# Transformer layer: causal rotary attention, then routed low-rank feed-forward

A Trainium2 kernel in raw Bass, and a series of changes to it. Each change is traced through the code, then its result is given.

The kernel runs one layer over 2048 rows of 128 features, cutting the queries into six `PIECES` and the scores into `UNITS`, each for one group of four heads. `pe` writes scores into three two-bank slots of `ps`, `act` exponentiates them, `pool` masks diagonal units, and `values` accumulates each group in `po`, which `dve` evacuates `LAG` = 5 units later. Projections and the feed-forward are cut into `JOBS` pinned to units by `PLACES`; their matmuls share the single bank `pm`, apart from four that use the spare slot of `ps`. `job_full` tells `dve` that a product is complete, and `job_fed` tells `pe` that its input is written or its bank has been read. Finishes 0 to 3 pass through "A" to "F" inside the unit loop, and the last two tiles go through `end_of_chunk`.

## The inputs

The reference program's inputs, by name, type and shape:

~~~text
L0_attn_x: float32 [1, 2048, 128]
L0_attn_w_qkv: float32 [128, 384]
L0_attn_w_out: float32 [128, 128]
L0_ffn_base_W: float32 [128, 128]
L0_ffn_base_b: float32 [128]
L0_ffn_shared_A: float32 [16, 128]
L0_ffn_shared_B: float32 [128, 16]
L0_ffn_routed_A: float32 [6, 16, 128]
L0_ffn_routed_B: float32 [6, 128, 16]
L0_ffn_router_W: float32 [6, 128]
L0_ffn_router_b: float32 [6]
~~~

## The kernel

This version passes the check below. Parts that the changes do not touch are left out, as marked.

~~~python
from contextlib import ExitStack
import concourse.bass as bass
import numpy as np
from concourse import mybir
F32 = mybir.dt.float32
BF16 = mybir.dt.bfloat16
I32 = mybir.dt.int32
ALU = mybir.AluOpType
ACT = mybir.ActivationFunctionType
AX = mybir.AxisListType
P = 128
S = 2048
D = 128
H = 16
DH = D // H
NP = H // 2
HALF = NP * DH // 2
CH = 512
NC = S // CH
HALF_CH = CH // 2
TC = CH // P
NT = S // P
GH = 4
NG = H // GH
SQ = 32
TQ = CH // SQ
E, R = 6, 16
RD = R + E * R
SCALE = DH ** -0.5
EPS = 1e-5
BOUND = 60.0
MASKED = -3.0e38
ONE_ONE = float(np.array([0x3F803F80], np.uint32).view(np.float32)[0])
SLOTS = ((0, 0), (0, 1), (1, 0), (1, 1), (0, 2), (2, 0))
SHIFT = len(SLOTS)
SHIFT_ROWS = 3
SPAN = DH
SIDE = P // 2
K_ORDER = sorted((part, slot) for slot, (part, _) in enumerate(SLOTS))
Q_ORDER = sorted((part, slot) for slot, (_, part) in enumerate(SLOTS))
FIRST_BY_SP = (("K", 0), ("K", 1), ("K", 2), ("K", 3), ("K", 4), ("Q", 5))
FIRST_BY_ACT = (("Q", 0), ("Q", 3), ("Q", 4))
FIRST_BY_POOL = (("Q", 1), ("Q", 2), ("K", 5))
SECOND_BY_POOL = (0, 1, 2)
ROOT = 0.375 ** 0.2
NS = 3
NS_SMALL = 2
NPB = 8
LAG = 5
PREPS = ((0, 2), (2, 2), (4, 4), (8, 4), (12, 4))
PIECES = ((0, 2), (2, 2), (4, 4), (8, 4), (12, 2), (14, 2))
FINISHES = ((0, 4), (4, 4), (8, 4), (12, 2), (14, 2))
NPREP, NPIECE, NFINISH = len(PREPS), len(PIECES), len(FINISHES)
NEW_PREP = {next(i for i, (at, n) in enumerate(PIECES) if at + n > t0): p for p, (t0, _) in enumerate(PREPS)}
FINISH_OF = [next(f for f, (t0, n) in enumerate(FINISHES) if t0 <= at < t0 + n) for at, _ in PIECES]
END, END_TILES = FINISHES[-1]
SWAPPED_PREPS = 3
# ... lines 58 to 65 left out
def plan():
    units, blocks = [], []
    for i, (t0, tiles) in enumerate(PIECES):
        for g in range(NG):
# ... lines 70 to 73 left out
            for n, members in enumerate(work):
                mine = list(range(len(units), len(units) + len(members)))
                for kind, kt, pairs in members:
                    units.append(dict(i=i, g=g, kind=kind, kt=kt, pairs=pairs, diagonal=kt >= t0, block=len(blocks)))
                blocks.append(dict(i=i, g=g, units=mine, first=n == 0, last=n == len(work) - 1,
                                   diagonal=any(units[u]["diagonal"] for u in mine)))
    return units, blocks
UNITS, BLOCKS = plan()
MASKS_THROUGH = [sum(u["diagonal"] for u in UNITS[:n + 1]) for n in range(len(UNITS))]
FIRST_UNIT = [next(n for n, u in enumerate(UNITS) if u["i"] == i) for i in range(NPIECE)]
SLOT = [u % NS_SMALL if u < FIRST_UNIT[2] else (u - FIRST_UNIT[2] - 1) % NS for u in range(len(UNITS))]
LAST_IN_SLOT = [next((v for v in range(u - 1, -1, -1) if SLOT[v] == SLOT[u]), None) for u in range(len(UNITS))]
FIRST_IN_SPARE = SLOT.index(NS_SMALL)
NEW_KEYS_UNIT = {next(n for n, u in enumerate(UNITS) if u["i"] == i and u["diagonal"]): p for i, p in NEW_PREP.items()}
def blocks_by_unit():
    due = {}
    for b, block in enumerate(BLOCKS):
        due.setdefault(block["units"][-1] + LAG, []).append(b)
    return due
def pieces(unit_kind):
    return {"full": [(0, 0, CH, 0)],
            "ends": [(0, P, CH - P, 0), (2, CH - P, P, CH - P)],
            "mid": [(0, 2 * P, 2 * P, 0)],
            "wide": [(0, 0, 2 * P, 0)],
            "half": [(0, P, P, 0)]}[unit_kind]
def pair_step(unit_kind):
    return P if unit_kind == "half" else 2 * P
# ... lines 101 to 105 left out
        for dk, q0, n, place in pieces(UNITS[u]["kind"]):
            if len(UNITS[u]["pairs"]) == 2:
                sources = [(u, (j % 2) * CH + (j // 2) * step) for j in range(GH)]
            else:
                sources = [(block["units"][j // 2], (j % 2) * CH + place) for j in range(GH)]
            terms.append((kt + dk, q0, n, sources))
    return terms
FIRST_KEPT = ("Q1", "Q2", "RK", "BD", "B", "K1", "K2")
SECOND = ("Q", "QS", "Q1", "Q2", "K", "KS", "BD", "K1", "B", "K2")
LATER = ("L1", "L2", "L3", "T", "Q", "K", "Q1", "Q2", "BD", "B", "K1", "K2", "V")
FINISH = ("A", "O", "M1", "M2", "M3", "X", "R", "W1", "W2", "U", "F")
PRODUCT_JOBS = ("T", "Q", "QS", "K", "KS", "B", "V", "O", "X", "R", "U", "F")
INPUT_OF = {"T": "L3", "Q": "T", "K": "T", "V": "T", "B": "BD", "O": "A", "X": "M3", "R": "X", "U": "W2", "F": "U"}
READ_BY_ACT = (("T", 2), ("V", 2))
SPARE_BANK = {("Q", 2): 0, ("QS", 2): 1, ("K", 2): 0, ("KS", 2): 1}
LATE_FILLS = ([("Q", 0.0, 2 * TC + t) for t in range(TC)]
              + [("K", ONE_ONE, 3 * TC + t) for t in range(TC)] + [("Q", 0.0, 3 * TC + t) for t in range(TC)])
LATE_FILL_UNITS = range(FIRST_UNIT[2], FIRST_UNIT[2] + len(LATE_FILLS))
FILLS_BY_ACT = (2, 3, 4, 4)
FILLS_BY_POOL = (0, 1, 1 + TC, 1 + 3 * TC)
WARM_O, WARM_X, WARM_R, WARM_U, WARM_F = 8, 7, 2, 14, 2
WARM_START = 16
WARM_BOUND = 6
WARM_FLAG = 4
WARM_KEYS = 3
WARM_UNITS = (2,)
ORDER = (
    [(name, 1) for name in FIRST_KEPT],
    [(name, 2) for name in SECOND],
    [(name, 3) for name in LATER] + [(name, 0) for name in FINISH],
    [(name, 4) for name in LATER] + [(name, 1) for name in FINISH],
    [(name, 2) for name in FINISH],
    [(name, 3) for name in FINISH],
)
PLACES = (
    (0, 0, 0, 0, 2, 2, 3),
    (0, 1, 1, 3, 5, 6, 9, 10, 14, 15),
    (6, 8, 9, 11, 12, 18, 18, 18, 20, 27, 28, 29, 30, 33, 33, 33, 34, 36, 40, 44, 50, 50, 50, 51),
    (3, 3, 6, 8, 10, 16, 16, 17, 20, 26, 30, 32, 33, 35, 38, 38, 39, 41, 46, 51, 54, 55, 60, 68),
    (8, 9, 9, 12, 15, 17, 19, 24, 25, 31, 39),
    (5, 8, 8, 8, 8, 13, 22, 22, 22, 29, 37),
)
SMALL_PRODUCTS = (
    (("T", 2), ("Q", 2), ("B", 1), ("QS", 2)),
    (("V", 2), ("K", 2), ("KS", 2), ("B", 2)),
)
SMALL_PLACES = (
    (2, 4, 4, 7),
    (0, 1, 3, 12),
)
ACT_PLACES = (2, 9)
POOL_STACK_PLACE = 5
def schedule():
    jobs, at = [], {}
    for i, (mine, places) in enumerate(zip(ORDER, PLACES)):
        assert len(mine) == len(places)
        for job, place in zip(mine, places):
            at.setdefault(FIRST_UNIT[i] + place, []).append(len(jobs))
            jobs.append(job)
    return jobs, at
JOBS, JOBS_AT = schedule()
JOB = {job: n for n, job in enumerate(JOBS)}
def products():
    at = {}
    for i, (mine, places) in enumerate(zip(SMALL_PRODUCTS, SMALL_PLACES)):
        for job, place in zip(mine, places):
            at.setdefault(FIRST_UNIT[i] + place, []).append(job)
    for u in sorted(JOBS_AT):
        if u >= FIRST_UNIT[2]:
            at.setdefault(u, []).extend(JOBS[n] for n in JOBS_AT[u] if JOBS[n][0] in PRODUCT_JOBS)
    return at, [job for u in sorted(at) for job in at[u]]
PRODUCTS_AT, PRODUCTS = products()
COPIES_AT = dict(zip(ACT_PLACES, READ_BY_ACT))
FULL = {job: sum(other not in READ_BY_ACT for other in PRODUCTS[:n + 1]) for n, job in enumerate(PRODUCTS)}
def awaited(job):
    name, c = job
    mine = SPARE_BANK.get(job)
    before = [other for other in PRODUCTS[:PRODUCTS.index(job)] if SPARE_BANK.get(other) == mine]
    needs = before[-1:] + ([(INPUT_OF[name], c)] if name in INPUT_OF else [])
    return max((JOB[need] for need in needs if need in JOB), default=None)
AWAITED = {job: awaited(job) for job in PRODUCTS}
SPARE_READ = max(JOB[job] for job in SPARE_BANK)
FEEDS = sorted({n for n in AWAITED.values() if n is not None} | {SPARE_READ})
FED = {n: k + 1 for k, n in enumerate(FEEDS)}
def build(nc, x, w_qkv, rope_c, rope_s, w_out, w_down, w_up, w_base, router_b, ident, head_sum,
          own_side, lower, future, out):
    x_t = x.rearrange("(n p) d -> p n d", p=P)
    out_t = out.rearrange("(n p) d -> p n d", p=P)
    with ExitStack() as ctx:
        def sb(name, shape, dt=F32):
            return ctx.enter_context(nc.sbuf_tensor(name, shape, dt))
        def sem(name):
            return ctx.enter_context(nc.semaphore(name))
        wqkv = sb("wqkv", [P, 5, D])
# ... lines 200 to 228 left out
        mv = sb("mv", [P, 2, TC, 2])
        var = sb("var", [P, 2, TC])
        rstd = sb("rstd", [P, 2, TC])
        sq = sb("sq", [P, 3, TC])
        absmax = sb("absmax", [P, 2])
        kmax = sb("kmax", [P, 1])
        bnd = sb("bnd", [P, 1])
        bmax = sb("bmax", [1, 1])
        flag = sb("flag", [1, NPREP], I32)
        rec = sb("rec", [P, NG, TQ])
        ln = sb("ln", [P, TC, D])
        feat = sb("feat", [P, CH])
        lowT = sb("lowT", [P, TC, D])
        low_rank = sb("low_rank", [P, TC, P])
        lg = sb("lg", [P, TC, E])
        small = sb("small", [P, TC])
        chosen = sb("chosen", [P, TC])
        gate = sb("gate", [P, TC, E])
        above = sb("above", [P, TC, E, E])
        ties = sb("ties", [P, TC, E, E])
        rank = sb("rank", [P, TC, E])
        end_over = sb("end_over", [P, END_TILES, E, E])
        rmax = sb("rmax", [P, TC, H])
        mparts = sb("mparts", [P, TC, 2, SHIFT_ROWS, NP])
        mrest = sb("mrest", [P, TC, H])
        mbf = sb("mbf", [P, TC, H], BF16)
        mrow = sb("mrow", [2 * SHIFT_ROWS * NP, CH], BF16)
        ps = ctx.enter_context(nc.psum_tensor("ps", [P, NS, 2, CH], F32))
        po = ctx.enter_context(nc.psum_tensor("po", [P, CH], F32))
        pm = ctx.enter_context(nc.psum_tensor("pm", [P, CH], F32))
        def first_bank(p, name):
            which = ("Q", "QS", "K", "KS").index(name)
            return ps[:, 2 * p, which // 2, (which % 2) * HALF_CH:(which % 2 + 1) * HALF_CH]
        x_in = [sem(f"x_in{c}") for c in range(NC)]
        rope_in = [sem(f"rope_in{c}") for c in range(NC)]
        ident_in, qkv_in, const_in, ffn_in = sem("ident_in"), sem("qkv_in"), sem("const_in"), sem("ffn_in")
        zeroed = sem("zeroed")
        filled, filled_by_pool = sem("filled"), sem("filled_by_pool")
        ones_set = sem("ones_set")
        warm_ready = sem("warm_ready")
        vec = sem("vec")
        first_rows = sem("first_rows")
        first_turned = sem("first_turned")
# ... lines 272 to 282 left out
        queries_by_pool, queries_by_act = sem("queries_by_pool"), sem("queries_by_act")
        bound_ready = sem("bound_ready")
        bound_full = sem("bound_full")
        moments_ready = sem("moments_ready")
        pool_steps = sem("pool_steps")
        second_rows = sem("second_rows")
        v_ready = sem("v_ready")
        flag_ready = sem("flag_ready")
        job_fed = sem("job_fed")
        job_full = sem("job_full")
        scores_ready = sem("scores_ready")
        exp_ready = sem("exp_ready")
        masked = sem("masked")
        block_done = sem("block_done")
        o_free = sem("o_free")
        logits_ready = sem("logits_ready")
        logits_exp = sem("logits_exp")
        y_ready = sem("y_ready")
        end_turned = sem("end_turned")
        end_summed = sem("end_summed")
        end_rows = sem("end_rows")
        end_rows_turned = sem("end_rows_turned")
        end_input = sem("end_input")
        end_down = sem("end_down")
        end_logits = sem("end_logits")
        end_exp = sem("end_exp")
        end_shared = sem("end_shared")
        end_routed = sem("end_routed")
        end_low_turned = sem("end_low_turned")
        end_low = sem("end_low")
        end_full = sem("end_full")
        stored = sem("stored")
        max_masks = [sem(f"max_masks{p}") for p in range(NPREP)]
        max_scores = [sem(f"max_scores{p}") for p in range(NPREP)]
        max_taken = [sem(f"max_taken{p}") for p in range(NPREP)]
        max_vec = [sem(f"max_vec{p}") for p in range(NPREP)]
        max_rows = [sem(f"max_rows{p}") for p in range(NPREP)]
        max_stacked = [sem(f"max_stacked{p}") for p in range(NPREP)]
        block = ctx.enter_context(nc.Block())
        def columns(p):
            return slice(PREPS[p][0] * P, (PREPS[p][0] + PREPS[p][1]) * P)
        def local(p):
            at = PREPS[p][0] % TC * P
            return slice(at, at + PREPS[p][1] * P)
        def chunk(p):
            return PREPS[p][0] // TC
        def turned_bank(p):
            return (pm, po)[p][:, 0:HALF_CH]
        def at_flag(engine, p):
            engine.wait_ge(flag_ready, p + 1)
            return engine.value_load(flag[0:1, p:p + 1], min_val=0, max_val=1)
# ... lines 334 to 360 left out
        def normal_row(engine, dst, at, t, tile):
            return engine.tensor_scalar(dst, xs[:, tile, :], mv[:, at, t, 0:1], rstd[:, at, t:t + 1],
                                        ALU.subtract, ALU.mult)
        def side(stacked, e):
            return stacked[e * SIDE:(e + 1) * SIDE]
        def key_slot(r, p):
            return kst[r:P:SPAN, :, columns(p)]
        def query_slot(r, p):
            return qst[r:P:SPAN, :, columns(p)]
        def wait_for_fill(engine, p):
            engine.wait_ge(filled, FILLS_BY_ACT[chunk(p)])
            if FILLS_BY_POOL[chunk(p)]:
                engine.wait_ge(filled_by_pool, FILLS_BY_POOL[chunk(p)])
        def wait_for_keys(engine, p):
            by_pool = sum(which == "K" for which, _ in FIRST_BY_POOL) if p == 0 else len(SECOND_BY_POOL) if p == 1 else 0
            engine.wait_ge(keys_in[p], 16 * (len(SLOTS) - by_pool))
            if by_pool:
                engine.wait_ge(keys_by_pool[p], 16 * by_pool)
# ... lines 379 to 386 left out
        def product_bank(name, c):
            spare = SPARE_BANK.get((name, c))
            return pm[:, :] if spare is None else ps[:, NS_SMALL, spare, :]
        def first_stack(engine, start, issues, keys_arrived, queries_arrived):
            engine.wait_ge(filled, 2)
# ... lines 392 to 401 left out
        def _(sp):
            def load_rows(c):
                sp.dma_start(xs[:, c * TC:(c + 1) * TC, :], x_t[:, c * TC:(c + 1) * TC, :]).then_inc(x_in[c], 16)
            def load_rope(c, first=0, last=CH):
                cols = slice(c * CH + first, c * CH + last)
                sp.dma_start(cosT[:, c % 2, first:last], rope_c[:, cols]).then_inc(rope_in[c], 16)
                sp.dma_start(sinT[:, c % 2, first:last], rope_s[:, cols]).then_inc(rope_in[c], 16)
# ... lines 409 to 426 left out
            def store(f):
                t0, nt = FINISHES[f]
                sp.wait_ge(y_ready, f + 1)
                sp.dma_start(out_t[:, t0:t0 + nt, :], xs[:, t0:t0 + nt, :]).then_inc(stored, 16)
# ... lines 431 to 456 left out
            stack_maxima(4)
            for f in range(1, NFINISH - 1):
                store(f)
            for t in range(END_TILES):
                sp.wait_ge(y_ready, NFINISH + t)
                sp.dma_start(out_t[:, END + t:END + t + 1, :], xs[:, END + t:END + t + 1, :]).then_inc(stored, 16)
            sp.wait_ge(stored, 16 * (NFINISH - 1 + END_TILES))
        @block.gpsimd
        def _(pool):
            def fill(stacked, value, first, tiles):
                nc.gpsimd.memset(stacked[:, :, first * P:(first + tiles) * P].bitcast(F32),
                                 value).then_inc(filled_by_pool, 1)
# ... lines 469 to 471 left out
            def then(ins):
                steps[0] += 1
                ins.then_inc(pool_steps, 1)
                pool.wait_ge(pool_steps, steps[0])
# ... lines 476 to 480 left out
            for u, unit in enumerate(UNITS):
                if u in LATE_FILL_UNITS:
                    stacked, value, tile = LATE_FILLS[LATE_FILL_UNITS.index(u)]
                    fill(kst if stacked == "K" else qst, value, tile, 1)
                if u == POOL_STACK_PLACE:
                    for n in SECOND_BY_POOL:
                        part, r = K_ORDER[n]
# ... lines 488 to 500 left out
                for edge in edges:
                    ins = nc.gpsimd.affine_select(out=edge, in_=edge, compare_op=ALU.is_ge, fill=0.0, base=0,
                                                  pattern=[[0, edge.shape[1]], [1, P]], channel_multiplier=-1)
                ins.then_inc(masked, 1)
        @block.scalar
        def _(act):
            def fill_keys(c):
                nc.scalar.copy(kst[:, :, c * CH:(c + 1) * CH].bitcast(F32),
                               fillers[:, 0:1].unsqueeze(2).broadcast_to([P, NP, CH // 2])).then_inc(filled, 1)
            def fill_queries(c):
                nc.scalar.copy(qst[:, :, c * CH:(c + 1) * CH].bitcast(F32),
                               fillers[:, 1:2].unsqueeze(2).broadcast_to([P, NP, CH // 2])).then_inc(filled, 1)
            def turn(p):
                act.wait_ge(first_turned, p + 1)
                nc.scalar.copy(xnT[:, 0, local(p)], turned_bank(p)).then_inc(first_input, 1)
            def take_v(p):
                t0, nt = PREPS[p]
                act.wait_ge(first_v_full, p + 1)
                nc.scalar.copy(va[:, t0:t0 + nt, :, 0:DH],
                               turned_bank(p).rearrange("p (t h d) -> p t h d", t=nt, h=H)).then_inc(v_ready, 1)
            def copy_product(name, p):
                t0, nt = PREPS[p]
                act.wait_ge(act_full, READ_BY_ACT.index((name, p)) + 1)
                if name == "T":
                    nc.scalar.copy(xnT[:, chunk(p) % 2, :], pm[:, :]).then_inc(second_input, 1)
                else:
                    nc.scalar.copy(va[:, t0:t0 + nt, :, 0:DH],
                                   pm[:, :].rearrange("p (t h d) -> p t h d", t=nt, h=H)).then_inc(v_ready, 1)
            act.wait_ge(ones_set, 2)
            fill_keys(0)
# ... lines 531 to 546 left out
            for u, unit in enumerate(UNITS):
# ... lines 548 to 554 left out
                if u in COPIES_AT:
                    copy_product(*COPIES_AT[u])
                for n in JOBS_AT.get(u, ()):
                    if JOBS[n][0] == "R":
                        nt = FINISHES[JOBS[n][1]][1]
                        act.wait_ge(logits_ready, JOBS[n][1] + 1)
                        nc.scalar.activation(gate[:, 0:nt, :], lg[:, 0:nt, :], ACT.Exp).then_inc(logits_exp, 1)
            act.wait_ge(end_rows_turned, 1)
            nc.scalar.copy(feat[:, 0:END_TILES * P], pm[:, 0:END_TILES * P]).then_inc(end_input, 1)
            act.wait_ge(end_logits, 1)
            nc.scalar.activation(gate[:, 0:END_TILES, :], above[:, 0:END_TILES, 0, :], ACT.Exp).then_inc(end_exp, 1)
            by_tile = pm[:, 0:END_TILES * P].rearrange("p (t d) -> p t d", t=END_TILES)
            nc.scalar.copy(low_rank[:, 0:END_TILES, 0:R], by_tile[:, :, 0:R]).then_inc(end_shared, 1)
        @block.vector
        def _(dve):
            steps = [0]
            def then(ins):
                steps[0] += 1
                ins.then_inc(vec, 1)
                dve.wait_ge(vec, steps[0])
# ... lines 575 to 584 left out
            def rows(tile, nt, dst):
                for t in range(nt):
                    ins = normal_row(nc.vector, dst[:, t, :], 0, t, tile + t)
                then(ins)
            def normalise(f, groups, blocks):
                heads = oq[:, groups, blocks, :]
                shape = [P, groups.stop - groups.start, blocks.stop - blocks.start, DH]
                then(nc.vector.reciprocal(rec[:, groups, blocks], heads[:, :, :, DH]))
                then(nc.vector.tensor_tensor(att[:, f % 2, blocks, groups, :].rearrange("p b g d -> p g b d"),
                                             heads[:, :, :, 0:DH],
                                             rec[:, groups, blocks].unsqueeze(3).broadcast_to(shape), ALU.mult))
            def evacuate(block_index):
# ... lines 597 to 599 left out
                tile, nt = PIECES[i]
                first = (tile - FINISHES[f][0]) * P // SQ
                mine = slice(first, first + nt * P // SQ)
                dve.wait_ge(block_done, block_index + 1)
                nc.vector.transpose(oq[:, g, mine, :].rearrange("p b r -> p (b r)"),
                                    po[:, 0:nt * P]).then_inc(o_free, 1)
                dve.wait_ge(o_free, i * NG + g + 1)
                if f == NFINISH - 1:
                    normalise(f, slice(g, g + 1), mine)
                elif g == NG - 1 and tile + nt == sum(FINISHES[f]):
                    normalise(f, slice(0, NG), slice(0, FINISHES[f][1] * P // SQ))
            def rope(which, p, product, swapped):
                cols, c = local(p), chunk(p)
# ... lines 613 to 622 left out
            def add_up(which, p):
                cols = local(p)
                return nc.vector.tensor_tensor(rot[:, which, cols], rot[:, which, cols], rest[:, which, cols], ALU.add)
# ... lines 626 to 634 left out
            def split_second(which, p):
                cols = local(p)
                ready = (key_parts, query_parts)[which]
                nc.vector.tensor_copy(parts[:, which, 1, cols], rest[:, which, cols]).then_inc(ready, 1)
                dve.wait_ge(ready, 3 * p + 2)
                nc.vector.tensor_tensor(parts[:, which, 2, cols], rest[:, which, cols], parts[:, which, 1, cols],
                                        ALU.subtract).then_inc(ready, 1)
            def bound(p):
                then(nc.vector.tensor_reduce(absmax[:, :], rot[:, :, local(p)], AX.X, ALU.max, apply_absolute_value=True))
                if p:
                    then(nc.vector.tensor_tensor(kmax[:, :], kmax[:, :], absmax[:, 0:1], ALU.max))
                else:
                    then(nc.vector.tensor_copy(kmax[:, :], absmax[:, 0:1]))
                return nc.vector.tensor_tensor(bnd[:, :], absmax[:, 1:2], kmax[:, :], ALU.mult)
            def set_flag(p, product):
                then(nc.vector.tensor_reduce(bmax[:, :], product[0:1, 0:H], AX.X, ALU.max))
                nc.vector.tensor_scalar(flag[0:1, p:p + 1], bmax[:, :], BOUND / SCALE, None, ALU.is_gt).then_inc(flag_ready, 1)
# ... lines 652 to 662 left out
            def choose(nt):
                mine, total, kept = gate[:, 0:nt, :], small[:, 0:nt], chosen[:, 0:nt]
                then(nc.vector.scalar_tensor_tensor(mine, rank[:, 0:nt, :], 1.5, mine, ALU.is_lt, ALU.mult))
                then(nc.vector.tensor_reduce(kept, mine, AX.X, ALU.add))
                then(nc.vector.scalar_tensor_tensor(total, total, 1e-6, kept, ALU.mult, ALU.add))
                then(nc.vector.reciprocal(total, total))
                then(nc.vector.tensor_tensor(mine, mine, total.unsqueeze(2).broadcast_to([P, nt, E]), ALU.mult))
            def take(n):
                name, c = JOBS[n]
                if (name, c) == ("B", 1):
                    row_maxima(0)
                if name in PRODUCT_JOBS:
                    dve.wait_ge(job_full, FULL[name, c])
                product = product_bank(name, c)
                if name in FINISH:
                    t0, nt = FINISHES[c]
                    tiles = slice(t0, t0 + nt)
                    by_tile = product[:, 0:nt * P].rearrange("p (t d) -> p t d", t=nt)
# ... lines 681 to 729 left out
                elif name == "R":
                    dve.wait_ge(ffn_in, 16 * 5)
                    mine, top = lg[:, 0:nt, :], small[:, 0:nt]
                    then(nc.vector.tensor_tensor(mine, by_tile[:, :, RD:RD + E],
                                                 rbias[:, :].unsqueeze(1).broadcast_to([P, nt, E]), ALU.add))
                    then(nc.vector.tensor_reduce(top, mine, AX.X, ALU.max))
                    nc.vector.tensor_tensor(mine, mine, top.unsqueeze(2).broadcast_to([P, nt, E]),
                                            ALU.subtract).then_inc(logits_ready, 1)
                    then(nc.vector.tensor_copy(low_rank[:, 0:nt, 0:RD], by_tile[:, :, 0:RD]))
# ... lines 739 to 749 left out
                elif name == "F":
                    nc.vector.tensor_tensor(xs[:, tiles, :], by_tile, xs[:, tiles, :], ALU.add).then_inc(y_ready, 1)
                    dve.wait_ge(y_ready, c + 1)
                if n in FED:
                    nc.vector.engine_nop().then_inc(job_fed, 1)
            def end_of_chunk():
                f, nt = NFINISH - 1, END_TILES
                tiles, wide = slice(END, END + nt), nt * P
                by_tile = pm[:, 0:wide].rearrange("p (t d) -> p t d", t=nt)
                last = ps[:, 1, 0, 0:wide].rearrange("p (t d) -> p t d", t=nt)
                scale = rstd[:, 0, :]
# ... lines 761 to 771 left out
                dve.wait_ge(end_down, 1)
                mine, top, less = lg[:, 0:nt, :], chosen[:, 0:nt], above[:, 0:nt, 0, :]
                for t in range(nt):
                    ins = nc.vector.scalar_tensor_tensor(lg[:, t, :], by_tile[:, t, RD:RD + E], scale[:, t:t + 1],
                                                         rbias[:, :], ALU.mult, ALU.add)
                then(ins)
                then(nc.vector.tensor_reduce(top, mine, AX.X, ALU.max))
                nc.vector.tensor_tensor(less, mine, top.unsqueeze(2).broadcast_to([P, nt, E]),
                                        ALU.subtract).then_inc(end_logits, 1)
                shape = [P, nt, E, E]
                this, other = mine.unsqueeze(3).broadcast_to(shape), mine.unsqueeze(2).broadcast_to(shape)
                tied, over = ties[:, 0:nt], end_over[:, 0:nt]
                then(nc.vector.tensor_tensor(tied, other, this, ALU.is_equal))
# ... lines 785 to 802 left out
                nc.vector.tensor_copy(lowT[0:RD + 1, 0:nt, :].rearrange("p t d -> p (t d)"),
                                      pm[0:RD + 1, 0:wide]).then_inc(end_low, 1)
                dve.wait_ge(end_full, 1)
                for t in range(nt):
                    nc.vector.scalar_tensor_tensor(xs[:, END + t, :], last[:, t, :], scale[:, t:t + 1], xs[:, END + t, :],
                                                   ALU.mult, ALU.add).then_inc(y_ready, 1)
            def rope_second(name):
                which, count = (1, 6) if name == "Q" else (0, 8)
                dve.wait_ge(first_full, count)
                rope(which, 1, first_bank(1, name), first_bank(1, name + "S"))
                then(add_up(which, 1))
                nc.vector.engine_nop().then_inc(second_read, 1)
            def row_maxima(p):
                tile, nt = PREPS[p]
                width = nt * P
                with dve.If(at_flag(dve, p) > 0):
# ... lines 819 to 827 left out
                    for t in range(nt):
                        keys = (tile + t + 1) * P
                        with dve.Fori(0, NP) as pair:
                            for e in range(2):
                                dve.wait_ge(max_scores[p], t * H + pair * 2 + (e + 1))
                                nc.vector.tensor_reduce(
                                    rmax[:, t, bass.ds(pair * 2 + e, 1)],
                                    ps[:, :, :, :].rearrange("p a b q -> p (a b q)")[:, 0:keys],
                                    AX.X, ALU.max).then_inc(max_taken[p], 1)
                    dve.wait_ge(max_taken[p], nt * H)
                    n = [0]
                    def after(ins):
                        n[0] += 1
                        ins.then_inc(max_vec[p], 1)
                        dve.wait_ge(max_vec[p], n[0])
# ... lines 843 to 885 left out
            dve.wait_ge(bound_full, 1)
            set_flag(0, pm[:, :])
            rope_second("Q")
            due = blocks_by_unit()
            for u in range(len(UNITS)):
                if u in FIRST_UNIT[1:] and FIRST_UNIT.index(u) in NEW_PREP:
                    row_maxima(NEW_PREP[FIRST_UNIT.index(u)])
                for b in due.get(u, ()):
                    if BLOCKS[b]["last"]:
                        evacuate(b)
                for n in JOBS_AT.get(u, ()):
                    take(n)
            for u in range(len(UNITS), len(UNITS) + LAG):
# ... lines 899 to 903 left out
        def _(pe):
            def scores(u):
# ... lines 906 to 909 left out
                if u == FIRST_IN_SPARE:
                    pe.wait_ge(job_fed, FED[SPARE_READ])
                for at, pair in enumerate(unit["pairs"]):
                    for dk, q0, n, place in pieces(unit["kind"]):
# ... lines 914 to 921 left out
            def values(b):
                blk = BLOCKS[b]
                last_unit = blk["units"][-1]
                i, g = blk["i"], blk["g"]
                if blk["diagonal"]:
                    pe.wait_ge(masked, MASKS_THROUGH[last_unit])
                    pe.wait_ge(v_ready, max(p for at, p in NEW_PREP.items() if at <= i) + 1)
                else:
                    pe.wait_ge(exp_ready, last_unit + 1)
                if blk["first"]:
                    group = i * NG + g
                    pe.wait_ge(v_ready, 2)
                    if group:
                        pe.wait_ge(o_free, group)
                terms = value_terms(blk)
                for m, (kt, q0, n, sources) in enumerate(terms):
                    for j, (u, at) in enumerate(sources):
                        ins = nc.tensor.matmul(po[32 * j:32 * j + DH + 1, q0:q0 + n],
                                               va[:, kt, g * GH + j, :], pbuf[:, u % NPB, at:at + n],
                                               start=blk["first"] and m == 0,
                                               stop=blk["last"] and m + 1 == len(terms), skip_group_check=True)
                ins.then_inc(block_done, 1)
            def base(product, nt):
                for t in range(nt):
                    nc.tensor.matmul(product[:, t * P:(t + 1) * P], feat[:, t * P:(t + 1) * P], wbase[:, :],
                                     start=t == 0, stop=False, skip_group_check=True)
            def project(p, name, product):
                which = ("K", "KS", "Q", "QS").index(name)
                return nc.tensor.matmul(product, wqkv[:, which, :], xnT[:, chunk(p) % 2, local(p)], start=True, stop=True)
            def project_v(p, product):
                at = local(p).start
                for t in range(PREPS[p][1]):
                    ins = nc.tensor.matmul(product[:, t * P:(t + 1) * P], xnT[:, chunk(p) % 2, at + t * P:at + (t + 1) * P],
                                           wqkv[:, 4, :], start=True, stop=True)
                return ins
            def sum_bound(product):
                return nc.tensor.matmul(product[0:1, 0:H], bnd[:, :], hsum[:, :], start=True, stop=True)
            def job(name, c):
                if AWAITED[name, c] is not None:
                    pe.wait_ge(job_fed, FED[AWAITED[name, c]])
                product = product_bank(name, c)
                tile = lambda t: slice(t * P, (t + 1) * P)
                nt = FINISHES[c][1] if name in FINISH else TC
                if (name, c) == ("Q", 2):
                    pe.wait_ge(second_read, 1)
                if (name, c) in (("QS", 2), ("K", 2)):
                    pe.wait_ge(second_read, 2)
                if name in ("Q", "QS", "K", "KS", "V") and c == 2:
                    pe.wait_ge(second_input, 1)
                if (name, c) == ("B", 1):
                    pe.wait_ge(second_input, 1)
                if (name, c) == ("B", 2):
                    pe.wait_ge(v_ready, 3)
                if name == "T":
                    if c == 2:
                        pe.wait_ge(second_rows, TC)
                    for t in range(TC):
                        ins = nc.tensor.transpose(product[:, tile(t)], xn[:, chunk(c) % 2, t, :], idf[:, :])
                elif name in ("K", "KS", "Q", "QS"):
                    ins = project(c, name, product)
                elif name == "V":
                    ins = project_v(c, product)
                elif name == "B":
                    ins = sum_bound(product)
                elif name == "O":
                    pe.wait_ge(ffn_in, 16 * 5)
                    for t in range(nt):
                        ins = nc.tensor.matmul(product[:, tile(t)], feat[:, tile(t)], wout[:, :], start=True, stop=True)
                elif name == "X":
                    for t in range(nt):
                        ins = nc.tensor.transpose(product[:, tile(t)], ln[:, t, :], idf[:, :])
                elif name == "R":
                    for t in range(nt):
                        ins = nc.tensor.matmul(product[:, t * P:t * P + RD + E], feat[:, tile(t)], wdown[:, :],
                                               start=True, stop=True)
                elif name == "U":
                    for t in range(nt):
                        ins = nc.tensor.transpose(product[0:RD + 1, tile(t)], low_rank[:, t, 0:RD + 1], idf[:, :])
                elif name == "F":
                    base(product, nt)
                    for t in range(nt):
                        ins = nc.tensor.matmul(product[:, tile(t)], lowT[0:RD + 1, t, :], wup[:, :], start=False, stop=True,
                                               skip_group_check=True)
                ins.then_inc(act_full if (name, c) in READ_BY_ACT else job_full, 1)
            def row_maxima(p):
                first, nt = PREPS[p]
                with pe.If(at_flag(pe, p) > 0):
                    pe.wait_ge(max_masks[p], 4)
                    wait_for_fill(pe, p)
                    wait_for_keys(pe, p)
                    if p:
                        pe.wait_ge(exp_ready, FIRST_UNIT[next(i for i, q in NEW_PREP.items() if q == p)])
                    for t in range(nt):
                        keys = (first + t + 1) * P
                        with pe.Fori(0, NP) as pair:
                            for e in range(2):
                                if t == 0 and e == 0:
                                    with pe.If(pair > 0):
                                        pe.wait_ge(max_taken[p], pair * 2)
                                    pe.nop()
                                else:
# ... lines 1023 to 1043 left out
            def keep_warm(times, left, right, into=ps[:, 1, 1, :]):
                for _ in range(times):
                    nc.tensor.matmul(into, left, right, start=True, stop=True)
            def end_of_chunk():
# ... lines 1048 to 1051 left out
                for t in range(END_TILES):
                    ins = nc.tensor.matmul(pm[:, tile(t)], feat[:, tile(t)], wout[:, :], start=True, stop=True)
                ins.then_inc(end_summed, 1)
                keep_warm(WARM_X, *hot)
                for t in range(END_TILES):
                    pe.wait_ge(end_rows, t + 1)
                    ins = nc.tensor.transpose(pm[:, tile(t)], ln[:, t, :], idf[:, :])
                ins.then_inc(end_rows_turned, 1)
                keep_warm(WARM_R, *hot)
                pe.wait_ge(end_input, 1)
                for t in range(END_TILES):
                    ins = nc.tensor.matmul(pm[:, t * P:t * P + RD + E], feat[:, tile(t)], wdown[:, :], start=True, stop=True)
                ins.then_inc(end_down, 1)
                base(ps[:, 1, 0, :], END_TILES)
                keep_warm(WARM_U, *hot)
                pe.wait_ge(end_shared, 1)
                pe.wait_ge(end_routed, 1)
                for t in range(END_TILES):
                    ins = nc.tensor.transpose(pm[0:RD + 1, tile(t)], low_rank[:, t, 0:RD + 1], idf[:, :])
                ins.then_inc(end_low_turned, 1)
                keep_warm(WARM_F, *hot)
                pe.wait_ge(end_low, 1)
                for t in range(END_TILES):
                    ins = nc.tensor.matmul(ps[:, 1, 0, tile(t)], lowT[0:RD + 1, t, :], wup[:, :], start=False, stop=True,
# ... lines 1076 to 1097 left out
            pe.wait_ge(bound_ready, 1)
            sum_bound(pm[:, :]).then_inc(bound_full, 1)
            keep_warm(WARM_FLAG, *hot)
            pe.wait_ge(ones_set, 4)
            pe.wait_ge(zeroed, 1)
            due = blocks_by_unit()
            for u in range(len(UNITS)):
                if u in FIRST_UNIT and FIRST_UNIT.index(u) in NEW_PREP:
                    p = NEW_PREP[FIRST_UNIT.index(u)]
                    row_maxima(p)
                    wait_for_fill(pe, p)
                    if p == 0:
                        keep_warm(WARM_KEYS, *hot)
                    wait_for_queries(pe, p)
                if u in NEW_KEYS_UNIT:
                    wait_for_keys(pe, NEW_KEYS_UNIT[u])
                scores(u)
                if u < len(WARM_UNITS):
                    keep_warm(WARM_UNITS[u], *hot, pm[:, :])
                for b in due.get(u, ()):
                    values(b)
                for name, c in PRODUCTS_AT.get(u, ()):
                    job(name, c)
            for u in range(len(UNITS), len(UNITS) + LAG):
                for b in due.get(u, ()):
                    values(b)
            end_of_chunk()
def rope_tables(order):
    inv = (np.float32(1.0) / np.float32(10000.0) ** (np.arange(0, DH, 2, dtype=np.float32) / np.float32(DH))).astype(np.float32)
    angle = (np.arange(S, dtype=np.float32)[:, None] * inv[None, :]).astype(np.float32)
    half = DH // 2
    d = order % DH
    cos, sin = np.cos(angle), np.sin(angle)
    sign = np.where(d < half, -1.0, 1.0).astype(np.float32)
    return np.ascontiguousarray(cos[:, d % half].T), np.ascontiguousarray((sin[:, d % half] * sign).T)
def kernel(L0_attn_x, L0_attn_w_qkv, L0_attn_w_out, L0_ffn_base_W, L0_ffn_base_b, L0_ffn_shared_A,
           L0_ffn_shared_B, L0_ffn_routed_A, L0_ffn_routed_B, L0_ffn_router_W, L0_ffn_router_b):
    from concourse import bacc
    from concourse.bass_utils import run_bass_kernel_spmd
    e, d, n = np.meshgrid(np.arange(2), np.arange(DH), np.arange(NP), indexing="ij")
    order = ((2 * n + e) * DH + d).reshape(-1)
    swapped = ((2 * n + e) * DH + (d + DH // 2) % DH).reshape(-1)
    j, g, d = np.meshgrid(np.arange(GH), np.arange(NG), np.arange(DH), indexing="ij")
    by_place = ((g * GH + j) * DH + d).reshape(-1)
    w = np.asarray(L0_attn_w_qkv)
# ... lines 1143 to 1164 left out
    }
    arrays = {name: np.ascontiguousarray(a) for name, a in arrays.items()}
    nc = bacc.Bacc("TRN2", target_bir_lowering=False, num_devices=1)
    args = {name: nc.dram_tensor(f"{name}_dram", a.shape, F32, kind="ExternalInput").ap() for name, a in arrays.items()}
    out = nc.dram_tensor("out_dram", (S, D), F32, kind="ExternalOutput").ap()
    build(nc, **args, out=out)
    result = run_bass_kernel_spmd(nc, [{f"{name}_dram": a for name, a in arrays.items()}], core_ids=[0])
    return result.results[0]["out_dram"].reshape(1, S, D)
~~~

## The check

Each version is built for the chip and then run in the instruction-level simulator with its race detector on. The run must end, and the outputs must be finite and agree with the reference within bounds. A version can fail by a data race (a PSUM bank conflict among them), a semaphore race, a deadlock, NaN or inf, wrong values, a read of memory that it has not written, or a refusal by the build. The simulator fills memory that was never written with NaN and refuses most reads of bytes that still belong to an earlier tile.

## Change 1, to the kernel above

~~~diff
--- before.py
+++ after.py
@@ -132,18 +132,18 @@
 ORDER = (
     [(name, 1) for name in FIRST_KEPT],
     [(name, 2) for name in SECOND],
-    [(name, 3) for name in LATER] + [(name, 0) for name in FINISH],
-    [(name, 4) for name in LATER] + [(name, 1) for name in FINISH],
-    [(name, 2) for name in FINISH],
-    [(name, 3) for name in FINISH],
+    [(name, 3) for name in LATER],
+    [(name, 4) for name in LATER] + [(name, 0) for name in FINISH],
+    [(name, 1) for name in FINISH],
+    [(name, 2) for name in FINISH] + [(name, 3) for name in FINISH],
 )
 PLACES = (
-    (0, 0, 0, 0, 2, 2, 3),
-    (0, 1, 1, 3, 5, 6, 9, 10, 14, 15),
-    (6, 8, 9, 11, 12, 18, 18, 18, 20, 27, 28, 29, 30, 33, 33, 33, 34, 36, 40, 44, 50, 50, 50, 51),
-    (3, 3, 6, 8, 10, 16, 16, 17, 20, 26, 30, 32, 33, 35, 38, 38, 39, 41, 46, 51, 54, 55, 60, 68),
-    (8, 9, 9, 12, 15, 17, 19, 24, 25, 31, 39),
-    (5, 8, 8, 8, 8, 13, 22, 22, 22, 29, 37),
+    (0, 0, 0, 0, 1, 4, 4),
+    (0, 1, 1, 3, 6, 6, 9, 11, 15, 15),
+    (6, 9, 10, 11, 12, 18, 22, 23, 25, 30, 34, 37, 40),
+    (3, 3, 5, 8, 11, 19, 26, 31, 34, 34, 35, 39, 40, 44, 46, 50, 50, 51, 54, 61, 61, 62, 68, 72),
+    (5, 9, 11, 12, 13, 17, 19, 22, 24, 27, 33),
+    (5, 7, 16, 18, 19, 19, 22, 24, 25, 31, 35, 38, 41, 44, 46, 51, 53, 54, 59, 60, 60, 62),
 )
 SMALL_PRODUCTS = (
     (("T", 2), ("Q", 2), ("B", 1), ("QS", 2)),
@@ -154,7 +154,7 @@
     (0, 1, 3, 12),
 )
 ACT_PLACES = (2, 9)
-POOL_STACK_PLACE = 5
+POOL_STACK_PLACE = 4
 def schedule():
     jobs, at = [], {}
     for i, (mine, places) in enumerate(zip(ORDER, PLACES)):
~~~

The change moves the `FINISH` jobs of finishes 0, 1 and 2 to other pieces, rewrites `PLACES`, and lowers `POOL_STACK_PLACE` to 4. Two things are to be checked: whether each `att[:, f % 2]` half is read by its "A" job before `normalise` refills it, and whether every job lands on a unit the loops reach, with no cycle of waits through `job_full` and `job_fed`.

`evacuate` runs `LAG` = 5 units after a block's last unit, so `normalise` fills finishes 0, 1, 2 and 3 at `FIRST_UNIT[2]`, `[3]`, `[4]` and `[5]` plus 4. "A" now stands at `FIRST_UNIT[3]` + 44, `FIRST_UNIT[4]` + 5, and `FIRST_UNIT[5]` + 5 and + 38. Finish 2 refills half 0 after the first; finish 4 refills it no sooner than `FIRST_UNIT[5]` + 20, since its group 0 spans 16 key tiles. Finish 3 refills half 1 after the second. Every "A" falls between fill and refill.

Piece 5 has 256 queries, which only "wide" and "half" units fit, one key tile each: 16 × 4 = 64 units, above place 62. From `FIRST_UNIT[2]` on, products follow `JOBS` unit for unit, and `AWAITED` names earlier jobs.

Earlier, the take of `("B", 1)` at unit 1 waits for `pe` at unit 4, which needs `("BD", 1)` from unit 0. "K1" and "K2" follow at unit 4, and the first `values`, hence the first wait on `masked` there, comes no sooner than unit 5. In piece 1, products at +1, +3 and +12 await takes at +0, +1 and +9. No circle closes.

Verdict: it passes the check.

Result: the version passed the check.

## Change 2, to the kernel above

~~~diff
--- before.py
+++ after.py
@@ -124,6 +124,7 @@
 FILLS_BY_ACT = (2, 3, 4, 4)
 FILLS_BY_POOL = (0, 1, 1 + TC, 1 + 3 * TC)
 WARM_O, WARM_X, WARM_R, WARM_U, WARM_F = 8, 7, 2, 14, 2
+BASE_LEAD = 2
 WARM_START = 16
 WARM_BOUND = 6
 WARM_FLAG = 4
@@ -175,6 +176,8 @@
             at.setdefault(u, []).extend(JOBS[n] for n in JOBS_AT[u] if JOBS[n][0] in PRODUCT_JOBS)
     return at, [job for u in sorted(at) for job in at[u]]
 PRODUCTS_AT, PRODUCTS = products()
+JOB_UNIT = {JOBS[n]: u for u, mine in JOBS_AT.items() for n in mine}
+BASES_AT = {max(JOB_UNIT["U", f] + 1, JOB_UNIT["F", f] - BASE_LEAD): f for f in range(NFINISH - 1)}
 COPIES_AT = dict(zip(ACT_PLACES, READ_BY_ACT))
 FULL = {job: sum(other not in READ_BY_ACT for other in PRODUCTS[:n + 1]) for n, job in enumerate(PRODUCTS)}
 def awaited(job):
@@ -998,7 +1001,6 @@
                     for t in range(nt):
                         ins = nc.tensor.transpose(product[0:RD + 1, tile(t)], low_rank[:, t, 0:RD + 1], idf[:, :])
                 elif name == "F":
-                    base(product, nt)
                     for t in range(nt):
                         ins = nc.tensor.matmul(product[:, tile(t)], lowT[0:RD + 1, t, :], wup[:, :], start=False, stop=True,
                                                skip_group_check=True)
@@ -1118,6 +1120,10 @@
                     values(b)
                 for name, c in PRODUCTS_AT.get(u, ()):
                     job(name, c)
+                if u in BASES_AT:
+                    f = BASES_AT[u]
+                    pe.wait_ge(job_fed, FED[AWAITED["F", f]])
+                    base(pm, FINISHES[f][1])
             for u in range(len(UNITS), len(UNITS) + LAG):
                 for b in due.get(u, ()):
                     values(b)
~~~

The change takes the `base` matmuls out of the "F" job and issues them from the PE unit loop at units computed in `BASES_AT`. Two things are to be checked: whether `base(pm, ...)` precedes the "F" matmuls in PE order for every finish in `BASES_AT`, and whether `pm` is free of earlier readers when `base` starts and untouched by other products until "F".

Finish 0's jobs end the third list of `PLACES`: "U" at 50 and "F" at 51, counted from `FIRST_UNIT[2]`. The key in `BASES_AT` is max(50 + 1, 51 - 2) = 51, the unit of "F" itself. There `pe` runs `job(name, c)` before it tests `if u in BASES_AT`, so `base` follows the "F" matmuls. Finishes 1, 2 and 3 get 66, 37 and 35 against "F" at 68, 39 and 37, in the right order.

The last "F" matmul of finish 0 raises `job_full` to 16: six small products, five of `LATER`, then "O", "X", "R", "U", "F". That releases the `dve` add of `pm` into `xs`. The late `base` waits only for the take of "U", which "F" had already awaited, so its four matmuls write `pm` with nothing ordering them against that read. The Trainium skill's page "PSUM — Partial Sum Buffer" says such a pair on one bank and quadrant collides unarbitrated.

Finish 0 also lacks its base term, but values are compared only after the run, and the race detector meets the read first.

Verdict: it fails with a data race.

Result: the version failed with a data race.

~~~text
PsumBankConflict: PSUM bank conflict (core 0): DVE READ(pm) and the earlier PE WRITE(pm) both use PSUM bank 7, partitions 0-31, and nothing orders them: the earlier instruction is PE instruction #529 and engine DVE is only synchronized with PE instructions through #525. Two engines may not access one 2048-byte PSUM bank within the same 32-partition quadrant at the same time, reads included and whether or not their bytes overlap (here partitions 0-127 on PE and 0-127 on DVE): the bank is one single-ported RAM per partition and the hardware does not arbitrate. On trn2 the NEFF runs to completion and NRT reports TRAINIUM_NC_ERROR_TYPE_PSUM_COLLISION (NRT_EXEC_COMPLETED_WITH_ERR, code 1004), a colliding read can return corrupted data and a colliding Activation or DVE write is mostly dropped; measured for every pairing of a PE write, an Activation read or write and a DVE read or write in one block, clean across quadrants and across banks. Order the two with a semaphore wait, or put them on different banks. (neuron-cc's scheduler fences such pairs, in a pass concourse does not run; Tile serializes the accesses to each PSUM bank.)
[cut]
~~~

## Change 3, to the kernel above

~~~diff
--- before.py
+++ after.py
@@ -124,6 +124,7 @@
 FILLS_BY_ACT = (2, 3, 4, 4)
 FILLS_BY_POOL = (0, 1, 1 + TC, 1 + 3 * TC)
 WARM_O, WARM_X, WARM_R, WARM_U, WARM_F = 8, 7, 2, 14, 2
+BASE_LEAD = 2
 WARM_START = 16
 WARM_BOUND = 6
 WARM_FLAG = 4
@@ -175,6 +176,8 @@
             at.setdefault(u, []).extend(JOBS[n] for n in JOBS_AT[u] if JOBS[n][0] in PRODUCT_JOBS)
     return at, [job for u in sorted(at) for job in at[u]]
 PRODUCTS_AT, PRODUCTS = products()
+JOB_UNIT = {JOBS[n]: u for u, mine in JOBS_AT.items() for n in mine}
+BASES_AT = {max(JOB_UNIT["U", f] + 1, JOB_UNIT["F", f] - BASE_LEAD): f for f in range(NFINISH - 1)}
 COPIES_AT = dict(zip(ACT_PLACES, READ_BY_ACT))
 FULL = {job: sum(other not in READ_BY_ACT for other in PRODUCTS[:n + 1]) for n, job in enumerate(PRODUCTS)}
 def awaited(job):
@@ -1118,6 +1121,10 @@
                     values(b)
                 for name, c in PRODUCTS_AT.get(u, ()):
                     job(name, c)
+                if u in BASES_AT:
+                    f = BASES_AT[u]
+                    pe.wait_ge(job_fed, FED[AWAITED["F", f]])
+                    base(pm, FINISHES[f][1])
             for u in range(len(UNITS), len(UNITS) + LAG):
                 for b in due.get(u, ()):
                     values(b)
~~~

The change adds `base(pm, ...)` calls to the PE unit loop at units computed in `BASES_AT`, while the "F" job keeps its own `base` call. Two things are to be checked: whether the `base` inside "F" restarts `pm` so that `wbase` counts once, and whether each added `base` writes `pm` only when no result there is still to be read by `dve`.

Inside "F", `base(product, nt)` issues its first matmul with `start=t == 0`. By the Trainium skill's page "PSUM — Partial Sum Buffer" this clears the written-bits of the whole 2 KiB bank over the quadrants written, here all four. The later tiles of that `base` find clear bits and overwrite, and the `lowT` matmuls then add. Whatever an earlier `base` left is discarded, so `wbase` counts once in what "F" computes.

For finish 0, "U" and "F" stand at places 50 and 51 after `FIRST_UNIT[2]`, so the key in `BASES_AT` is max(51, 49) = 51, the unit of "F". The `pe` loop calls `job(name, c)` before testing `if u in BASES_AT`: the added `base` comes after "F" has raised `job_full` to `FULL["F", 0]` = 16.

That count releases `dve` to read `pm` in `nc.vector.tensor_tensor(xs[:, tiles, :], by_tile, xs[:, tiles, :], ALU.add)`. The added `base` waits only on `FED[AWAITED["F", f]]`, the take of "U", already met. Its four writes over 128 partitions of `pm` are unordered against that read of the same bank: a data race.

Verdict: it fails with a data race.

Result: the version failed with a data race.

~~~text
PsumBankConflict: PSUM bank conflict (core 0): DVE READ(pm) and the earlier PE WRITE(pm) both use PSUM bank 7, partitions 0-31, and nothing orders them: the earlier instruction is PE instruction #533 and engine DVE is only synchronized with PE instructions through #529. Two engines may not access one 2048-byte PSUM bank within the same 32-partition quadrant at the same time, reads included and whether or not their bytes overlap (here partitions 0-127 on PE and 0-127 on DVE): the bank is one single-ported RAM per partition and the hardware does not arbitrate. On trn2 the NEFF runs to completion and NRT reports TRAINIUM_NC_ERROR_TYPE_PSUM_COLLISION (NRT_EXEC_COMPLETED_WITH_ERR, code 1004), a colliding read can return corrupted data and a colliding Activation or DVE write is mostly dropped; measured for every pairing of a PE write, an Activation read or write and a DVE read or write in one block, clean across quadrants and across banks. Order the two with a semaphore wait, or put them on different banks. (neuron-cc's scheduler fences such pairs, in a pass concourse does not run; Tile serializes the accesses to each PSUM bank.)
[cut]
~~~
